# Two graph attention layers, each with residual addition and layer normalisation

A Trainium2 kernel in raw Bass, and a series of changes to it. Each change is traced through the code, then its result is given.

For each of two layers the kernel computes softmax attention over 8192 nodes by splitting neighbours by the sign of the score, so that every exponential factors into a row term and a column term. GpSimd streams adjacency batches into the four slots of `adj_sb`, ScalarE writes the signs of the scores, and VectorE turns both into the masks `s1_sb` and `s2_sb`. TensorE multiplies the masks by the three bf16 parts in `hs_sb` and accumulates one group of eight blocks in the eight PSUM banks of `acc`. ScalarE and VectorE then drain the sums and apply division, activation, residual and normalisation while the next group runs. Semaphore counts alone order the engines, and bytes of `hs_flat` serve as scratch during each layer's `prepare`.

## The reference

~~~python
import numpy as np
import jax
import jax.numpy as jnp
def _softmax(x, axis=-1):
    return jax.nn.softmax(x, axis=axis)
def _gelu(x):
    return jax.nn.gelu(x, approximate=True)
def _silu(x):
    return jax.nn.silu(x)
def _sigmoid(x):
    return jax.nn.sigmoid(x)
def _layernorm(x, axis=-1, eps=1e-05):
    m = jnp.mean(x, axis=axis, keepdims=True)
    v = jnp.var(x, axis=axis, keepdims=True)
    return (x - m) / jnp.sqrt(v + eps)
def _scatter_add(tgt, idx, src, axis=0):
    return tgt.at[idx].add(src)
def _segment_sum(src, seg, n):
    return jax.ops.segment_sum(src, seg, n)
kernel_name = 'mk_adj_resnorm_d2_adj_r2_16d374'
def setup_inputs(seed: int=0):
    np.random.seed(seed)
    _w = jnp.asarray
    def _rec_inputs():
        import jax
        import jax.numpy as jnp
        _gk = jax.random.key(seed)
        x = -9.806e-05 + 1 * jax.random.normal(jax.random.fold_in(_gk, 1), (8192, 64), jnp.float32)
        _w = (1.0 + jnp.arange(8192, dtype=jnp.float32)) ** (-0.5)
        _w = _w / _w.mean()
        _pij = jnp.clip(0.000488281 * _w[:, None] * _w[None, :], 0.0, 1.0)
        _a = jax.random.uniform(jax.random.fold_in(_gk, 2), (8192, 8192)) < _pij
        adj = _a.astype(jnp.int32)
        return (x, adj)
    x, adj = _rec_inputs()
    def _L0_gnn_setup():
        import jax, jax.numpy as jnp
        import numpy as np
        ALPHA = 0.2
        MASK_VAL = -9000000000000000.0
        key = jax.random.key(seed)
        k1, k2, k3 = jax.random.split(key, 3)
        N, D = (4096, 64)
        h = jax.random.normal(k1, (N, D), dtype=jnp.float32)
        adj = jax.random.randint(k2, (N, N), 0, 2, dtype=jnp.int32)
        a = jax.random.normal(k3, (2 * D, 1), dtype=jnp.float32) * (1.414 / np.sqrt(D))
        return {'h': h, 'adj': adj, 'a': a}
    _L0_gnn_all = _L0_gnn_setup()
    _L0_gnn_in = {k: v for k, v in _L0_gnn_all.items() if k in ('a',)}
    del _L0_gnn_all
    def _L1_gnn_setup():
        import jax, jax.numpy as jnp
        import numpy as np
        N = 4096
        F_IN = 64
        F_OUT = 64
        NEG_SLOPE = 0.01
        MASK_FILL = -1000000000000.0
        key = jax.random.key(seed)
        k1, k2, k3, k4 = jax.random.split(key, 4)
        x = jax.random.normal(k1, (N, F_IN), dtype=jnp.float32)
        adj_matrix = jax.random.randint(k2, (N, N), 0, 2, dtype=jnp.int32)
        W = jax.random.normal(k3, (F_IN, F_OUT), dtype=jnp.float32) * (1.0 / np.sqrt(F_IN))
        a = jax.random.normal(k4, (2 * F_IN, 1), dtype=jnp.float32) * (1.0 / np.sqrt(2 * F_IN))
        return {'x': x, 'adj_matrix': adj_matrix, 'W': W, 'a': a}
    _L1_gnn_all = _L1_gnn_setup()
    _L1_gnn_in = {k: v for k, v in _L1_gnn_all.items() if k in ('W', 'a')}
    del _L1_gnn_all
    return {'x': x, 'adj': adj, 'L0_gnn_a': _L0_gnn_in['a'], 'L1_gnn_W': _L1_gnn_in['W'], 'L1_gnn_a': _L1_gnn_in['a']}
def reference(x, adj, L0_gnn_a, L1_gnn_W, L1_gnn_a):
    import jax
    import jax.numpy as jnp
    def _L0_gnn_ref(h, adj, a):
        import jax, jax.numpy as jnp
        import numpy as np
        ALPHA = 0.2
        MASK_VAL = -9000000000000000.0
        D = h.shape[1]
        wh1 = h @ a[:D, :]
        wh2 = h @ a[D:, :]
        e = wh1 + wh2.T
        e = jnp.where(e > 0, e, ALPHA * e)
        scores = jnp.where(adj > 0, e, MASK_VAL)
        attention = jax.nn.softmax(scores, axis=1)
        h_prime = attention @ h
        return jax.nn.relu(h_prime)
    def _L1_gnn_ref(x, adj_matrix, W, a):
        import jax, jax.numpy as jnp
        import numpy as np
        N = 4096
        F_IN = 64
        F_OUT = 64
        NEG_SLOPE = 0.01
        MASK_FILL = -1000000000000.0
        h = x @ W
        a1 = a[:F_OUT, 0]
        a2 = a[F_OUT:, 0]
        f1 = h @ a1
        f2 = h @ a2
        e = jax.nn.leaky_relu(f1[:, None] + f2[None, :], NEG_SLOPE)
        e = jnp.where(adj_matrix > 0, e, MASK_FILL)
        attention = jax.nn.softmax(e, axis=1)
        h_prime = attention @ h
        return jax.nn.elu(h_prime)
    x = _layernorm(x + _L0_gnn_ref(x, adj, L0_gnn_a), axis=-1)
    x = _layernorm(x + _L1_gnn_ref(x, adj, L1_gnn_W, L1_gnn_a), axis=-1)
    return x
_drawn_inputs = setup_inputs
def setup_inputs(seed=0):
    import zlib
    import numpy as np
    out = dict(_drawn_inputs(seed))
    spreads = {}
    factors = {}
    for name, (base, spread) in spreads.items():
        noise = np.random.default_rng([zlib.crc32(name.encode()), seed]).standard_normal(out[name].shape)
        drawn = base * np.exp(spread * noise) if base else spread * noise
        out[name] = jnp.asarray(drawn.astype(out[name].dtype))
    for name, factor in factors.items():
        out[name] = (out[name] * factor).astype(out[name].dtype)
    return out
~~~

## The kernel

This version passes the check below.

~~~python
import numpy as np
import concourse.bass as bass
from concourse import mybir
from contextlib import ExitStack
FP32 = mybir.dt.float32
BF16 = mybir.dt.bfloat16
FP16 = mybir.dt.float16
INT16 = mybir.dt.int16
UINT16 = mybir.dt.uint16
INT32 = mybir.dt.int32
ALU = mybir.AluOpType
ACT = mybir.ActivationFunctionType
AX = mybir.AxisListType
P = 128
N = 8192
F = 64
FE = F + 1
BLOCKS = N // P
GROUPS = 8
GB = BLOCKS // GROUPS
GN = GB * P
JB = 4
BATCHES = BLOCKS // JB
UNROLL = 4
QUADS = BATCHES // UNROLL
CONSTS = 8 * 16
PARTS_PER_QUAD = GROUPS // QUADS
PARTS = 3
HALF = GB // 2
BANK = 512
HUGE = 2.0 ** 100
PLUS_BITS = 0x3C00
EPS = 1e-5
SLOPES = (0.2, 0.01)
ADJ_SLOTS, S1_SLOTS, S2_SLOTS = 4, 2, 4
SLOTS = (S1_SLOTS, S2_SLOTS)
LB = GROUPS * BATCHES
LAYER_FREES = 2 + 2 * GROUPS
SUM_AFTER = 0
EARLY = 4
ROOT_AFTER_XT = 5
ELU_AFTER, ROOT_AFTER = 6, 10
FREE = 1
FINISH_STEPS = (16, 17)
def build(nc, x_rows, x_cols, adj_t, a0_row, a0, a1, w, w_t, out):
    ctx = ExitStack()
    def sb(name, shape, dt=FP32):
        return ctx.enter_context(nc.sbuf_tensor(name, shape, dt))
    def sem(name):
        return ctx.enter_context(nc.semaphore(name))
    with ctx:
        x_sb = sb("x_sb", [P, BLOCKS, F])
        h_sb = sb("h_sb", [P, BLOCKS, FE])
        hs_flat = sb("hs_flat", [P, BLOCKS * 2 * PARTS * FE], BF16)
        hs_sb = hs_flat[:, :].rearrange("p (b s t f) -> p b s t f", b=BLOCKS, s=2, t=PARTS)
        u_row = sb("u_row", [P, N])
        adj_sb = sb("adj_sb", [P, ADJ_SLOTS, JB, GN], BF16)
        sign_sb = sb("sign_sb", [P, S2_SLOTS, JB, GN], FP16)
        s1_sb = sb("s1_sb", [P, S1_SLOTS, JB, GN], BF16)
        s2_sb = sign_sb[:, :, :, :].bitcast(BF16)
        stage = sb("stage", [P, GB, 2, FE])
        stage_2 = sb("stage_2", [P, GB, 2, FE])
        num = stage_2[:, :, 0, :]
        tmp = stage_2[:, :, 1, :]
        words = hs_flat[:, :].bitcast(FP32)
        xt_sb = words[:, 0:N // 2].rearrange("p (c n) -> p c n", c=GROUPS)
        product = words[:, N // 2:N].rearrange("p (b f) -> p b f", b=BLOCKS)
        hsum_group = words[:, N:N + GROUPS * FE].rearrange("p (c f) -> p c f", c=GROUPS)
        ident = sb("ident", [P, P])
        ones = sb("ones", [P, P])
        a_row = sb("a_row", [P, 2, F])
        a0_sb = sb("a0_sb", [P, 2])
        w_ext = sb("w_ext", [P, F + 2])
        a_wide = [sb("a0_wide", [P, P]), sb("a1_wide", [P, P])]
        a1_sb = sb("a1_sb", [F, 2])
        w_t_sb = sb("w_t_sb", [F, 2, F])
        uv = sb("uv", [P, BLOCKS, 2])
        v_huge = sb("v_huge", [P, BLOCKS])
        fac = sb("fac", [P, 4, BLOCKS])
        peak = sb("peak", [P, BLOCKS])
        vmax_part = sb("vmax_part", [P, 1])
        vmax_one = sb("vmax_one", [1, 1])
        vmax = sb("vmax", [P, 1])
        hsum_part = sb("hsum_part", [P, FE])
        hsum = sb("hsum", [P, FE])
        small = sb("small", [P, 6, GB])
        acc = ctx.enter_context(nc.psum_tensor("acc", [P, GB, BANK], FP32))
        consts_loaded = sem("consts_loaded")
        x_loaded = sem("x_loaded")
        xt_loaded = sem("xt_loaded")
        ident_made = sem("ident_made")
        adj_loaded = [sem(f"adj_loaded{i}") for i in range(ADJ_SLOTS)]
        w_projected = sem("w_projected")
        w_ready = sem("w_ready")
        xt_made = sem("xt_made")
        xt_copied = sem("xt_copied")
        u_made = sem("u_made")
        h_made = sem("h_made")
        v_ready = sem("v_ready")
        u_cleared = sem("u_cleared")
        u_copied = sem("u_copied")
        h_copied = sem("h_copied")
        stat_in = sem("stat_in")
        stat_out = sem("stat_out")
        exp_in = sem("exp_in")
        exp_out = sem("exp_out")
        vector_step = sem("vector_step")
        parts_ready = sem("parts_ready")
        stage_filled = sem("stage_filled")
        part_made = sem("part_made")
        sign_ready = sem("sign_ready")
        adj_read = sem("adj_read")
        masks_ready = sem("masks_ready")
        masks_used = sem("masks_used")
        half_summed = sem("half_summed")
        first_copied = sem("first_copied")
        acc_free = sem("acc_free")
        mid_added = sem("mid_added")
        stage_read = sem("stage_read")
        elu_in = sem("elu_in")
        elu_out = sem("elu_out")
        norm_in = sem("norm_in")
        norm_ln = sem("norm_ln")
        norm_out = sem("norm_out")
        rows_ready = sem("rows_ready")
        out_sent = sem("out_sent")
        block = ctx.enter_context(nc.Block())
        def of_group(g):
            return bass.ds(g * GB, GB)
        sums = acc[:, :, 0:2 * PARTS * FE].rearrange("p b (s t f) -> p b s t f", s=2, t=PARTS)
        def u_banks(layer, c):
            first = 2 * (c % 4) if layer == 0 else 2 + 2 * (c % 2)
            return acc[:, first:first + 2, :]
        h_banks = acc[:, 6:8, :].rearrange("p r (m c) -> p r m c", m=HALF)
        @block.gpsimd
        def _(pool):
            pool.memset(ident[:, :], 0.0).then_inc(ident_made, 1)
            pool.wait_ge(ident_made, 1)
            pool.affine_select(out=ident[:, :], in_=ident[:, :], compare_op=ALU.not_equal, fill=1.0,
                               base=0, pattern=[[-1, P]], channel_multiplier=1).then_inc(ident_made, 1)
            def load(batch, k):
                pool.dma_start(adj_sb[:, k, :, :].rearrange("p j i -> p (j i)"),
                               adj_t[bass.ds(batch * P, P), :]).then_inc(adj_loaded[k], 16)
            pool.wait_ge(x_loaded, 16)
            pool.wait_ge(xt_loaded, 16)
            for layer in range(2):
                if layer == 0:
                    for k in range(ADJ_SLOTS):
                        load(k, k)
                with pool.Fori(1 - layer, LB // UNROLL) as q:
                    for k in range(UNROLL):
                        pool.wait_ge(adj_read, layer * LB + q * UNROLL + k + 1 - ADJ_SLOTS)
                        load(q * UNROLL + k, k)
        @block.sync
        def _(sp):
            for half in range(2):
                rows = slice(half * F, (half + 1) * F)
                sp.dma_start(a0_sb[rows, :], a0).then_inc(consts_loaded, 16)
                sp.dma_start(w_ext[rows, 0:F], w).then_inc(consts_loaded, 16)
                sp.dma_start(w_t_sb[:, half, :], w_t).then_inc(consts_loaded, 16)
            sp.dma_start(a1_sb[:, :], a1).then_inc(consts_loaded, 16)
            sp.dma_start(a_row[:, :, :].rearrange("p k f -> p (k f)"), a0_row.to_broadcast([P, 2 * F]))\
                .then_inc(consts_loaded, 16)
            sp.dma_start(x_sb[:, :, :], x_rows).then_inc(x_loaded, 16)
            with sp.Fori(0, GROUPS) as g:
                sp.wait_ge(rows_ready, FREE + GROUPS + g + 1)
                sp.dma_start(out[:, of_group(g), :], x_sb[:, of_group(g), :]).then_inc(out_sent, 16)
            sp.wait_ge(out_sent, 16 * GROUPS)
        @block.tensor
        def _(pe):
            pe.sem_inc(masks_used, S2_SLOTS)
            pe.wait_ge(consts_loaded, CONSTS)
            nc.tensor.matmul(acc[:, 7, 0:2], w_t_sb[:, :, :].rearrange("k r m -> k (r m)"), a1_sb[:, :],
                             start=True, stop=True).then_inc(w_projected, 1)
            pe.wait_ge(w_ready, 1)
            pe.wait_ge(ident_made, 2)
            def project_u(layer, c):
                for half in range(2):
                    rows = slice(half * F, (half + 1) * F)
                    ins = nc.tensor.matmul(u_banks(layer, c)[:, half, :], a_wide[layer][rows, :],
                                           xt_sb[rows, c, :], start=True, stop=True)
                ins.then_inc(u_made, 1)
            def transpose(c):
                pe.wait_ge(rows_ready, FREE + c + 1)
                for m in range(HALF):
                    ins = nc.tensor.transpose(
                        acc[:, c % 2, m * P:(m + 1) * P],
                        x_sb[:, c * GB + 2 * m:c * GB + 2 * m + 2, :].rearrange("p b f -> p (b f)"), ident[:, :])
                ins.then_inc(xt_made, 1)
            def project_h(c):
                for m in range(HALF):
                    for half in range(2):
                        rows = slice(half * F, (half + 1) * F)
                        ins = nc.tensor.matmul(h_banks[:, half, m, 0:F + 2], xt_sb[rows, c, m * P:(m + 1) * P],
                                               w_ext[rows, :], start=True, stop=True)
                ins.then_inc(h_made, 1)
            def prepare(layer):
                if layer == 0:
                    pe.wait_ge(xt_loaded, 16)
                    for c in range(GROUPS):
                        if c >= 4:
                            pe.wait_ge(u_copied, c - 3)
                        project_u(layer, c)
                else:
                    pe.wait_ge(acc_free, LAYER_FREES)
                    transpose(0)
                    transpose(1)
                    for c in range(GROUPS):
                        pe.wait_ge(xt_copied, c + 1)
                        if c >= 2:
                            pe.wait_ge(u_copied, GROUPS + c - 1)
                        project_u(layer, c)
                        if c >= 1:
                            pe.wait_ge(h_copied, 1 + c)
                        project_h(c)
                        if c + 2 < GROUPS:
                            transpose(c + 2)
                pe.wait_ge(u_copied, (layer + 1) * GROUPS)
                pe.wait_ge(stat_in, 2 * layer + 1)
                nc.tensor.transpose(acc[0:1, 0, 0:P], vmax_part[:, :], ident[:, :])
                nc.tensor.matmul(acc[:, 1, 0:FE], ones[:, :], hsum_part[:, :], start=True, stop=True)\
                    .then_inc(stat_out, 1)
                pe.wait_ge(stat_in, 2 * layer + 2)
                nc.tensor.matmul(acc[:, 0, P:P + 1], ones[0:1, :], vmax_one[:, :], start=True, stop=True)\
                    .then_inc(stat_out, 1)
            def quad(layer, g, q, first=False, last=False):
                for k in range(UNROLL):
                    batch = q * UNROLL + k
                    if k % 2 == 0:
                        pe.wait_ge(parts_ready, FREE + layer * GROUPS + PARTS_PER_QUAD * q + k // 2 + 1)
                    pe.wait_ge(masks_ready, layer * LB + g * BATCHES + batch + 1)
                    for b in range(GB):
                        if first and k == 0 and b % HALF == 0:
                            pe.wait_ge(acc_free, layer * LAYER_FREES + 2 * g + 1 + b // HALF)
                        for j in range(JB):
                            for s, mask in enumerate((s1_sb, s2_sb)):
                                ins = nc.tensor.matmul(
                                    acc[:, b, s * PARTS * FE:(s + 1) * PARTS * FE],
                                    mask[:, k % SLOTS[s], j, b * P:(b + 1) * P],
                                    hs_sb[:, bass.ds(batch * JB + j, 1), s, :, :].rearrange(
                                        "p o t f -> p (o t f)"),
                                    start=first and k == 0 and j == 0 and s == 0,
                                    stop=last and k == UNROLL - 1 and j == JB - 1 and s == 1,
                                    skip_group_check=True)
                        if last and k == UNROLL - 1 and b == HALF - 1:
                            ins.then_inc(half_summed, 1)
                    ins.then_inc(masks_used, 1)
            for layer in range(2):
                prepare(layer)
                with pe.Fori(0, GROUPS) as g:
                    quad(layer, g, 0, first=True)
                    with pe.Fori(1, QUADS - 1) as q:
                        quad(layer, g, q)
                    quad(layer, g, QUADS - 1, last=True)
        @block.scalar
        def _(act):
            def sign_block(layer, g, batch, j):
                ins = nc.scalar.activation(
                    sign_sb[:, batch % S2_SLOTS, j, :],
                    u_row[:, bass.ds((g + batch) * GN - batch * GN, GN)], ACT.Sign,
                    bias=v_huge[:, batch * JB + j:batch * JB + j + 1])
                if j == JB - 1:
                    ins.then_inc(sign_ready, 1)
            def sign(layer, g, batch):
                act.wait_ge(masks_used, layer * LB + g * BATCHES + batch + 1)
                for j in range(JB):
                    sign_block(layer, g, batch, j)
            def keep_u(layer, c):
                act.wait_ge(u_made, layer * GROUPS + c + 1)
                nc.scalar.copy(u_row[:, c * GN:(c + 1) * GN].rearrange("p (m r n) -> p r m n", m=HALF, r=2),
                               u_banks(layer, c).rearrange("p r (m n) -> p r m n", m=HALF)).then_inc(u_copied, 1)
            def round_parts(layer, pair, part):
                for k, buffer in enumerate((stage, stage_2)):
                    act.wait_ge(stage_filled, 2 * PARTS * (layer * GROUPS // 2 + pair) + 2 * part + k + 1)
                    nc.scalar.copy(hs_sb[:, of_group(2 * pair + k), :, part, :], buffer[:, :, :, :])\
                        .then_inc(part_made if part < PARTS - 1 else parts_ready, 1)
            def copy_first(layer, g):
                done = layer * GROUPS + g
                act.wait_ge(stage_read, FREE + done)
                for half in range(2):
                    if half == 0:
                        act.wait_ge(half_summed, done + 1)
                    else:
                        act.wait_ge(masks_used, S2_SLOTS + layer * LB + (g + 1) * BATCHES)
                    banks = slice(half * HALF, (half + 1) * HALF)
                    nc.scalar.copy(stage[:, banks, :, :], sums[:, banks, :, 0, :]).then_inc(first_copied, 1)
            def elu_exp(g):
                act.wait_ge(elu_in, g + 1)
                nc.scalar.activation(num[:, :, 0:F], num[:, :, 0:F], ACT.Exp).then_inc(elu_out, 1)
            def norm_root(layer, g):
                done = layer * GROUPS + g
                act.wait_ge(norm_in, done + 1)
                nc.scalar.activation(small[:, 3, :], small[:, 2, :], ACT.Ln).then_inc(norm_ln, 1)
                act.wait_ge(norm_ln, done + 1)
                nc.scalar.activation(small[:, 3, :], small[:, 3, :], ACT.Exp, scale=-0.5).then_inc(norm_out, 1)
            for layer in range(2):
                if layer == 0:
                    act.dma_start(xt_sb, x_cols).then_inc(xt_loaded, 16)
                    act.wait_ge(x_loaded, 16)
                    nc.scalar.copy(h_sb[:, :, 0:F], x_sb[:, :, :]).then_inc(h_copied, 1)
                else:
                    early = [(batch, j) for batch in range(EARLY) for j in range(JB)]
                    act.wait_ge(sign_ready, LB)
                    for c in range(GROUPS + 1):
                        if c < GROUPS:
                            act.wait_ge(xt_made, c + 1)
                            nc.scalar.copy(xt_sb[:, c, :], acc[:, c % 2, :]).then_inc(xt_copied, 1)
                        if c >= 1:
                            keep_u(1, c - 1)
                        if c == ROOT_AFTER_XT:
                            norm_root(0, GROUPS - 1)
                        if c == 3:
                            act.wait_ge(v_ready, 3)
                            act.wait_ge(u_cleared, 3)
                            act.wait_ge(masks_used, LB + S2_SLOTS)
                        if c >= 3:
                            for batch, j in early[:3]:
                                sign_block(1, 0, batch, j)
                            early = early[3:]
                if layer == 0:
                    for c in range(GROUPS):
                        keep_u(0, c)
                        if c == 3:
                            act.wait_ge(v_ready, 2)
                            act.wait_ge(u_cleared, 1)
                            sign(0, 0, 0)
                act.wait_ge(exp_in, layer + 1)
                nc.scalar.activation(fac[:, :, :], fac[:, :, :], ACT.Exp).then_inc(exp_out, 1)
                for part in range(PARTS):
                    round_parts(layer, 0, part)
                for batch in range(BATCHES):
                    q, k = divmod(batch, UNROLL)
                    if batch >= (1 if layer == 0 else EARLY):
                        sign(layer, 0, batch)
                    if q < QUADS - 1 and k > 0:
                        round_parts(layer, q + 1, k - 1)
                act.wait_ge(u_cleared, 2 * layer + 2)
                with act.Fori(1, GROUPS) as g:
                    for batch in range(BATCHES):
                        sign(layer, g, batch)
                        if batch == SUM_AFTER + 1:
                            copy_first(layer, g - 1)
                        if batch == ELU_AFTER and layer == 1:
                            elu_exp(g - 1)
                        if batch == ROOT_AFTER:
                            norm_root(layer, g - 1)
                copy_first(layer, GROUPS - 1)
                if layer == 1:
                    elu_exp(GROUPS - 1)
                    norm_root(layer, GROUPS - 1)
        @block.vector
        def _(dve):
            count = [0]
            def link(ins, base=None):
                count[0] += 1
                ins.then_inc(vector_step, 1)
                dve.wait_ge(vector_step, count[0] if base is None else base + count[0])
            def wide(ap, n, dim=2):
                shape = [P, GB, n]
                return ap.unsqueeze(dim).to_broadcast(shape)
            tt, ts, stt = nc.vector.tensor_tensor, nc.vector.tensor_scalar, nc.vector.scalar_tensor_tensor
            for free in (stage_read, parts_ready, rows_ready):
                dve.sem_inc(free, FREE)
            nc.vector.memset(h_sb[:, :, F:FE], 1.0)
            nc.vector.memset(ones[:, :], 1.0)
            dve.wait_ge(consts_loaded, CONSTS)
            ts(a_wide[0][:, :], a0_sb[:, 0:1].to_broadcast([P, P]), HUGE, None, ALU.mult)
            dve.wait_ge(w_projected, 1)
            link(nc.vector.tensor_copy(w_ext[:, F:F + 2], acc[:, 7, 0:2]))
            ts(a_wide[1][:, :], w_ext[:, F:F + 1].to_broadcast([P, P]), HUGE, None, ALU.mult).then_inc(w_ready, 1)
            def clear_u(layer, first, last):
                dve.wait_ge(u_copied, layer * GROUPS + last)
                bits = u_row[:, first * GN:last * GN].bitcast(INT32)
                ts(bits, bits, -2, None, ALU.bitwise_and).then_inc(u_cleared, 1)
            def lift_v(blocks):
                link(ts(v_huge[:, blocks], uv[:, blocks, 1], HUGE, 2.0 ** -30, ALU.mult, ALU.add))
                v_bits = v_huge[:, blocks].bitcast(INT32)
                ts(v_bits, v_bits, 1, None, ALU.bitwise_or).then_inc(v_ready, 1)
            def keep_h(c):
                blocks = of_group(c)
                dve.wait_ge(h_made, c + 1)
                nc.vector.tensor_copy(uv[:, blocks, :].rearrange("p (m r) c -> p r m c", r=2),
                                      h_banks[:, :, :, F:F + 2])
                nc.vector.tensor_copy(h_sb[:, blocks, 0:F].rearrange("p (m r) c -> p r m c", r=2),
                                      h_banks[:, :, :, 0:F]).then_inc(h_copied, 1)
            def sum_h(c):
                link(nc.vector.reduce_sum(hsum_group[:, c, :],
                                          h_sb[:, of_group(c), :].rearrange("p b f -> p f b"), AX.X))
            def multiply_a(k):
                link(tt(product, x_sb[:, :, :], a_row[:, k, :].unsqueeze(1).to_broadcast([P, BLOCKS, F]), ALU.mult))
            def prepare(layer):
                if layer == 0:
                    dve.wait_ge(x_loaded, 16)
                    for k in (1, 0):
                        multiply_a(k)
                        link(nc.vector.reduce_sum(uv[:, :, k], product, AX.X))
                        if k == 1:
                            lift_v(slice(0, 2 * GB))
                            lift_v(slice(2 * GB, BLOCKS))
                            clear_u(0, 0, 1)
                    dve.wait_ge(h_copied, 1)
                    for c in range(GROUPS):
                        sum_h(c)
                else:
                    finish = {0: scale, 1: mean_if_alone, 2: divide, 3: centre, 4: variance, 5: normalise}
                    for c in range(GROUPS):
                        if c in finish:
                            finish[c](0, GROUPS - 1, 0)
                        keep_h(c)
                        dve.wait_ge(h_copied, 1 + c + 1)
                        sum_h(c)
                        if c == 1:
                            lift_v(slice(0, 2 * GB))
                            clear_u(1, 0, 1)
                        if c == 6:
                            classify(1, 0, 0)
                    lift_v(slice(2 * GB, BLOCKS))
                nc.vector.reduce_max(vmax_part[:, :], uv[:, :, 1], AX.X)
                nc.vector.reduce_sum(hsum_part[:, :], hsum_group[:, :, :].rearrange("p c f -> p f c"), AX.X)\
                    .then_inc(stat_in, 1)
                if layer == 0:
                    classify(0, 0, 0)
                dve.wait_ge(stat_out, 2 * layer + 1)
                nc.vector.tensor_copy(hsum[:, :], acc[:, 1, 0:FE])
                nc.vector.reduce_max(vmax_one[:, :], acc[0:1, 0, 0:P], AX.X).then_inc(stat_in, 1)
                dve.wait_ge(stat_out, 2 * layer + 2)
                nc.vector.tensor_copy(vmax[:, :], acc[:, 0, P:P + 1]).then_inc(acc_free, 2)
                dve.wait_ge(acc_free, layer * LAYER_FREES + 2)
                ts(fac[:, 0, :], uv[:, :, 0], vmax[:, :], None, ALU.add)
                ts(fac[:, 1, :], uv[:, :, 0], vmax[:, :], SLOPES[layer], ALU.add, ALU.mult)
                ts(fac[:, 2, :], uv[:, :, 1], vmax[:, :], None, ALU.subtract)
                link(ts(fac[:, 3, :], uv[:, :, 1], vmax[:, :], SLOPES[layer], ALU.subtract, ALU.mult))
                link(tt(peak[:, :], fac[:, 0, :], fac[:, 1, :], ALU.max))
                tt(fac[:, 0, :], fac[:, 0, :], peak[:, :], ALU.subtract)
                tt(fac[:, 1, :], fac[:, 1, :], peak[:, :], ALU.subtract).then_inc(exp_in, 1)
                dve.wait_ge(exp_out, layer + 1)
            def multiply(layer, pair):
                for k, buffer in enumerate((stage, stage_2)):
                    blocks = of_group(2 * pair + k)
                    dve.wait_ge(parts_ready, FREE + layer * GROUPS + max(2 * pair + k - 1, 0))
                    tt(buffer[:, :, 0, :], h_sb[:, blocks, :], wide(fac[:, 2, blocks], FE), ALU.mult)
                    tt(buffer[:, :, 1, :], h_sb[:, blocks, :], wide(fac[:, 3, blocks], FE), ALU.mult)\
                        .then_inc(stage_filled, 1)
            def take_away(layer, pair, part):
                for k, buffer in enumerate((stage, stage_2)):
                    rounded = hs_sb[:, of_group(2 * pair + k), :, part, :]
                    dve.wait_ge(part_made, 2 * (PARTS - 1) * (layer * GROUPS // 2 + pair) + 2 * part + k + 1)
                    tt(buffer[:, :, :, :], buffer[:, :, :, :], rounded, ALU.subtract).then_inc(stage_filled, 1)
            def classify(layer, g, batch):
                t, k = layer * LB + g * BATCHES + batch, batch % ADJ_SLOTS
                adj = adj_sb[:, k, :, :].bitcast(INT16)
                kind = sign_sb[:, k, :, :].bitcast(INT16)
                dve.wait_ge(adj_loaded[k], 16 * (layer * LB // UNROLL + g * QUADS + batch // UNROLL + 1))
                dve.wait_ge(sign_ready, t + 1)
                tt(kind, adj, sign_sb[:, k, :, :].bitcast(UINT16), ALU.min).then_inc(adj_read, 1)
            def compare(layer, g, batch):
                t, k = layer * LB + g * BATCHES + batch, batch % S2_SLOTS
                kind = sign_sb[:, k, :, :].bitcast(INT16)
                dve.wait_ge(adj_read, t + 1)
                dve.wait_ge(masks_used, t + 1 + S2_SLOTS - S1_SLOTS)
                ts(s1_sb[:, batch % S1_SLOTS, :, :], kind, float(PLUS_BITS), None, ALU.is_equal)
                ts(s2_sb[:, k, :, :], kind, float(PLUS_BITS), None, ALU.is_gt).then_inc(masks_ready, 1)
            def add_parts(layer, g):
                for half in range(2):
                    banks = slice(half * HALF, (half + 1) * HALF)
                    dve.wait_ge(first_copied, 2 * (layer * GROUPS + g) + half + 1)
                    step = layer * GROUPS * 2 + 2 * g + half
                    tt(stage[:, banks, :, :], stage[:, banks, :, :], sums[:, banks, :, 1, :], ALU.add)\
                        .then_inc(mid_added, 1)
                    dve.wait_ge(mid_added, step + 1)
                    tt(stage[:, banks, :, :], stage[:, banks, :, :], sums[:, banks, :, 2, :], ALU.add)\
                        .then_inc(acc_free, 1)
            y, o = num[:, :, 0:F], tmp[:, :, 0:F]
            def scale(layer, g, base):
                rows = of_group(g)
                dve.wait_ge(acc_free, layer * LAYER_FREES + 2 + 2 * (g + 1))
                dve.wait_ge(rows_ready, FREE + layer * GROUPS + g)
                tt(num, stage[:, :, 0, :], wide(fac[:, 0, rows], FE), ALU.mult)
                link(tt(tmp, stage[:, :, 1, :], wide(fac[:, 1, rows], FE), ALU.mult), base)
                tt(num, num, tmp, ALU.add).then_inc(stage_read, 1)
            def mean_if_alone(layer, g, base):
                dve.wait_ge(stage_read, FREE + layer * GROUPS + g + 1)
                link(ts(small[:, 0, :], num[:, :, F], 0.0, None, ALU.is_equal), base)
                link(tt(tmp, wide(hsum[:, :], FE, 1), wide(small[:, 0, :], FE), ALU.mult), base)
                link(tt(num, num, tmp, ALU.add), base)
            def divide(layer, g, base):
                link(nc.vector.reciprocal(small[:, 1, :], num[:, :, F]), base)
                link(tt(o, num[:, :, 0:F], wide(small[:, 1, :], F), ALU.mult), base)
                if layer == 0:
                    link(stt(y, o, 0.0, x_sb[:, of_group(g), :], ALU.max, ALU.add), base)
                else:
                    ts(y, o, 0.0, None, ALU.min).then_inc(elu_in, 1)
            def elu(layer, g, base):
                if layer == 1:
                    dve.wait_ge(elu_out, g + 1)
                    link(stt(y, o, 0.0, y, ALU.max, ALU.add), base)
                    link(stt(y, y, -1.0, x_sb[:, of_group(g), :], ALU.add, ALU.add), base)
            def centre(layer, g, base):
                link(nc.vector.reduce_sum(small[:, 0, :], y, AX.X), base)
                link(ts(small[:, 1, :], small[:, 0, :], 1.0 / F, None, ALU.mult), base)
                link(tt(y, y, wide(small[:, 1, :], F), ALU.subtract), base)
            def variance(layer, g, base):
                link(tt(o, y, y, ALU.mult), base)
                link(nc.vector.reduce_sum(small[:, 0, :], o, AX.X), base)
                ts(small[:, 2, :], small[:, 0, :], 1.0 / F, EPS, ALU.mult, ALU.add).then_inc(norm_in, 1)
            def normalise(layer, g, base):
                root, t = small[:, 3, :], small[:, 4, :]
                dve.wait_ge(norm_out, layer * GROUPS + g + 1)
                link(tt(t, root, root, ALU.mult), base)
                link(tt(t, t, small[:, 2, :], ALU.mult), base)
                link(ts(t, t, -0.5, 1.5, ALU.mult, ALU.add), base)
                link(tt(small[:, 5, :], root, t, ALU.mult), base)
                tt(x_sb[:, of_group(g), :], num[:, :, 0:F], wide(small[:, 5, :], F), ALU.mult)\
                    .then_inc(rows_ready, 1)
            for layer in range(2):
                if layer == 1:
                    dve.wait_ge(masks_used, S2_SLOTS + LB)
                    dve.wait_ge(sign_ready, LB)
                prepare(layer)
                multiply(layer, 0)
                compare(layer, 0, 0)
                take_away(layer, 0, 0)
                take_away(layer, 0, 1)
                for batch in range(BATCHES):
                    q, k = divmod(batch, UNROLL)
                    if batch > 0:
                        classify(layer, 0, batch)
                        compare(layer, 0, batch)
                    if q < QUADS - 1 and k == 0:
                        multiply(layer, q + 1)
                    elif q < QUADS - 1 and k < PARTS:
                        take_away(layer, q + 1, k - 1)
                    if batch == BATCHES - 3:
                        clear_u(layer, 1, GROUPS)
                pieces = {1: scale, 2: mean_if_alone, 4: divide, 7: elu, 8: centre, 9: variance, 12: normalise}
                start, steps = count[0], FINISH_STEPS[layer]
                with dve.Fori(1, GROUPS) as g:
                    base = (g - 1) * steps
                    for batch in range(BATCHES):
                        classify(layer, g, batch)
                        if batch == SUM_AFTER + 1:
                            add_parts(layer, g - 1)
                        compare(layer, g, batch)
                        if batch in pieces:
                            pieces[batch](layer, g - 1, base)
                assert count[0] - start == steps
                count[0] = start + (GROUPS - 1) * steps
                add_parts(layer, GROUPS - 1)
                if layer == 1:
                    for piece in pieces.values():
                        piece(layer, GROUPS - 1, 0)
    return nc
def kernel(x, adj, L0_gnn_a, L1_gnn_W, L1_gnn_a):
    import concourse.bacc as bacc
    from concourse.bass_utils import run_bass_kernel_spmd
    x, adj, a0, w, a1 = (np.asarray(v) for v in (x, adj, L0_gnn_a, L1_gnn_W, L1_gnn_a))
    adj_t = adj.reshape(GROUPS, GN, BATCHES, JB, P).transpose(0, 2, 4, 3, 1)
    arrays = {
        "x_rows": x.reshape(BLOCKS, P, F).transpose(1, 0, 2),
        "x_cols": x.reshape(GROUPS, HALF, 2, P, F).transpose(2, 4, 0, 1, 3).reshape(2 * F, GROUPS, HALF * P),
        "adj_t": adj_t.reshape(GROUPS * BATCHES * P, JB * GN),
        "a0_row": a0.T,
        "a0": a0.reshape(2, F).T,
        "a1": a1.reshape(2, F).T,
        "w": w,
        "w_t": w.T,
    }
    arrays = {name: np.ascontiguousarray(v) for name, v in arrays.items()}
    nc = bacc.Bacc("TRN2", target_bir_lowering=False, num_devices=1)
    args = [nc.dram_tensor(name, v.shape, mybir.dt.from_np(v.dtype), kind="ExternalInput").ap()
            for name, v in arrays.items()]
    out = nc.dram_tensor("out", (P, BLOCKS, F), FP32, kind="ExternalOutput").ap()
    build(nc, *args, out)
    result = run_bass_kernel_spmd(nc, [arrays], core_ids=[0]).results[0]["out"]
    return result.transpose(1, 0, 2).reshape(N, F)
~~~

## The check

Each version is built for the chip and then run in the instruction-level simulator with its race detector on. The run must end, and the outputs must be finite and agree with the reference within bounds. A version can fail by a data race (a PSUM bank conflict among them), a semaphore race, a deadlock, NaN or inf, wrong values, a read of memory that it has not written, or a refusal by the build. The simulator fills memory that was never written with NaN and refuses most reads of bytes that still belong to an earlier tile.

## Change 1, to the kernel above

~~~diff
--- before.py
+++ after.py
@@ -215,7 +215,6 @@
                         project_h(c)
                         if c + 2 < GROUPS:
                             transpose(c + 2)
-                pe.wait_ge(u_copied, (layer + 1) * GROUPS)
                 pe.wait_ge(stat_in, 2 * layer + 1)
                 nc.tensor.transpose(acc[0:1, 0, 0:P], vmax_part[:, :], ident[:, :])
                 nc.tensor.matmul(acc[:, 1, 0:FE], ones[:, :], hsum_part[:, :], start=True, stop=True)\
~~~

The change deletes the tensor engine's `u_copied` wait that stands in `prepare` before the transpose of `vmax_part` and the `hsum_part` matmul. Two things are to be checked: whether every `keep_u` read of banks 0 and 1 of `acc` finishes before those two instructions write there, and whether every `keep_u` read of banks 2 to 7 finishes before the first `quad` of each layer writes them.

In layer 0 `u_banks` starts chunk `c` at bank `2 * (c % 4)`, so `keep_u(0, 4)` reads banks 0 and 1 and raises `u_copied` to 5. The remaining `pe.wait_ge(u_copied, c - 3)` reaches only 4, at `c` = 7. TensorE's next wait is `stat_in` at 1. VectorE raises it after waiting for `u_copied` at 1 in `clear_u(0, 0, 1)` and for `h_copied` at 1. No wait covers the fifth copy, so the transpose into `acc[0:1, 0, 0:P]` can write bank 0 while ScalarE reads it. By the Trainium skill's page "PSUM — Partial Sum Buffer" that is a bank collision. The `hsum_part` matmul has the same fault in bank 1, but is issued after the transpose.

For banks 2 to 7, the first `quad` waits for `parts_ready` at 2 in layer 0 and 10 in layer 1. The raising `round_parts` copy stands behind the layer's eight `keep_u` copies on ScalarE, whose queue that page calls strict FIFO. Those reads are ordered; the read of bank 0 is not.

Verdict: it fails with a data race.

Result: the version failed with a data race.

~~~text
PsumBankConflict: PSUM bank conflict (core 0): PE WRITE(acc) and the earlier Activation READ(acc) both use PSUM bank 0, partitions 0-31, and nothing orders them: the earlier instruction is Activation instruction #11 and engine PE is only synchronized with Activation instructions through #6. Two engines may not access one 2048-byte PSUM bank within the same 32-partition quadrant at the same time, reads included and whether or not their bytes overlap (here partitions 0-127 on Activation and 0-0 on PE): the bank is one single-ported RAM per partition and the hardware does not arbitrate. On trn2 the NEFF runs to completion and NRT reports TRAINIUM_NC_ERROR_TYPE_PSUM_COLLISION (NRT_EXEC_COMPLETED_WITH_ERR, code 1004), a colliding read can return corrupted data and a colliding Activation or DVE write is mostly dropped; measured for every pairing of a PE write, an Activation read or write and a DVE read or write in one block, clean across quadrants and across banks. Order the two with a semaphore wait, or put them on different banks. (neuron-cc's scheduler fences such pairs, in a pass concourse does not run; Tile serializes the accesses to each PSUM bank.)
[cut]
~~~

## Change 2, to the kernel above

~~~diff
--- before.py
+++ after.py
@@ -37,7 +37,12 @@
 LB = GROUPS * BATCHES
 LAYER_FREES = 2 + 2 * GROUPS
 SUM_AFTER = 0
-EARLY = 4
+U_PAIRS = (3, 2)
+FIND_PEAK_AFTER = 3
+SPREAD_PEAK_AFTER = 4
+SIGNS_AFTER_U = GROUPS - 4
+EARLY = 2
+EARLY_PER_COPY = -(-EARLY * JB // (GROUPS - 2))
 ROOT_AFTER_XT = 5
 ELU_AFTER, ROOT_AFTER = 6, 10
 FREE = 1
@@ -66,6 +71,9 @@
         xt_sb = words[:, 0:N // 2].rearrange("p (c n) -> p c n", c=GROUPS)
         product = words[:, N // 2:N].rearrange("p (b f) -> p b f", b=BLOCKS)
         hsum_group = words[:, N:N + GROUPS * FE].rearrange("p (c f) -> p c f", c=GROUPS)
+        product_u = sign_sb[:, 2:4, :, :].rearrange("p k j i -> p (k j i)").bitcast(FP32)\
+            .rearrange("p (b f) -> p b f", b=BLOCKS)
+        hsum_half = words[:, N:N + BLOCKS // 2 * FE].rearrange("p (b f) -> p b f", f=FE)
         ident = sb("ident", [P, P])
         ones = sb("ones", [P, P])
         a_row = sb("a_row", [P, 2, F])
~~~

The change lowers `EARLY` from 4 to 2, adds constants that nothing else shown uses, and defines two views, `product_u` and `hsum_half`. Two things are to be checked: whether layer 1 still issues each `sign_block` of group 0 once, in order and after its `masks_used` and `v_ready` waits, and whether `product_u` and `hsum_half` have element counts and strides that their `bitcast` and `rearrange` calls accept.

`early` now holds 2 × 4 = 8 pairs, and passes `c` = 3, 4 and 5 take 3, 3 and 2 of them. The later loop calls `sign(1, 0, batch)` from `batch` = 2, so each block is issued once, in order. Before the first pair ScalarE waits for `v_ready` at 3, which covers blocks 0 to 15, and `masks_used` at 132. Batches 2 and 3 use blocks 8 to 15 and wait for `masks_used` at 131 and 132; layer 0 leaves it at 4 + 128 = 132. `classify(1, 0, 0)` needs `sign_ready` at 129, given in pass 4. Ahead of `sign(1, 0, 2)` ScalarE needs `exp_in` and `stage_filled` counts that VectorE raises before `classify(1, 0, 2)`, so no circle forms.

`product_u` takes 2 × 4 × 1024 = 8192 contiguous FP16 elements, which are 4096 FP32 words, or 64 × 64. `words` has 12480 FP32 words; `hsum_half` takes 8192 to 10271, and 2080 words split into 32 × 65. Both views are well formed.

Verdict: it passes the check.

Result: the version passed the check.

## Change 3, on top of change 2

~~~diff
--- before.py
+++ after.py
@@ -42,6 +42,7 @@
 SPREAD_PEAK_AFTER = 4
 SIGNS_AFTER_U = GROUPS - 4
 EARLY = 2
+WORDS = BLOCKS * PARTS * FE
 EARLY_PER_COPY = -(-EARLY * JB // (GROUPS - 2))
 ROOT_AFTER_XT = 5
 ELU_AFTER, ROOT_AFTER = 6, 10
@@ -68,12 +69,12 @@
         num = stage_2[:, :, 0, :]
         tmp = stage_2[:, :, 1, :]
         words = hs_flat[:, :].bitcast(FP32)
-        xt_sb = words[:, 0:N // 2].rearrange("p (c n) -> p c n", c=GROUPS)
-        product = words[:, N // 2:N].rearrange("p (b f) -> p b f", b=BLOCKS)
-        hsum_group = words[:, N:N + GROUPS * FE].rearrange("p (c f) -> p c f", c=GROUPS)
+        xt_sb = words[:, WORDS - N // 2:WORDS].rearrange("p (c n) -> p c n", c=GROUPS)
+        product = words[:, 0:N // 2].rearrange("p (b f) -> p b f", b=BLOCKS)
+        hsum_group = words[:, N // 2:N // 2 + GROUPS * FE].rearrange("p (c f) -> p c f", c=GROUPS)
         product_u = sign_sb[:, 2:4, :, :].rearrange("p k j i -> p (k j i)").bitcast(FP32)\
             .rearrange("p (b f) -> p b f", b=BLOCKS)
-        hsum_half = words[:, N:N + BLOCKS // 2 * FE].rearrange("p (b f) -> p b f", f=FE)
+        hsum_half = words[:, N // 2:N // 2 + BLOCKS // 2 * FE].rearrange("p (b f) -> p b f", f=FE)
         ident = sb("ident", [P, P])
         ones = sb("ones", [P, P])
         a_row = sb("a_row", [P, 2, F])
~~~

The change moves `xt_sb` to the end of `words`, and `product`, `hsum_group` and `hsum_half` toward its start. Two things are to be checked: whether `round_parts` writes each range of `hs_sb` only after the last reads of the views now sharing it, and whether layer 1 writes `xt_sb` and `hsum_group` only after layer 0's matmuls have read the `hs_sb` bytes beneath them.

One group of `hs_sb` is 8 × 195 = 1560 words. `product`, words 0 to 4095, lies under groups 0 to 2; `hsum_group`, 4096 to 4615, under group 2; `xt_sb`, 8384 to 12479, under groups 5 to 7. VectorE reads `product` through a linked `reduce_sum` and reads `hsum_group` before raising the `stat_in` that `stat_out` answers. Both waits precede `exp_in`, and `round_parts` needs `stage_filled`, raised later still. The last readers of `xt_sb` raise `u_made` to 8 or 16, awaited by `keep_u`, and `h_made` to 8, awaited by `keep_h(7)` ahead of layer 1's `exp_in`. Every `round_parts` of the layer follows.

In layer 1 the copy into `xt_sb` waits for `xt_made`, raised by `transpose(0)` behind all of layer 0's matmuls. The Trainium skill's page "TensorE: Matmul & The Clock Gate" says matmuls end in program order, so those bytes have been read. `sum_h` follows `dve.wait_ge(masks_used, S2_SLOTS + LB)`, which is 4 + 128, every layer 0 batch. Both reuses are ordered.

Verdict: it passes the check.

Result: the version passed the check.
